# A change to a kernel

A Trainium2 kernel in raw Bass. Each change is traced through the code before it is run; then its result is given, and at the end why.

## The inputs

From the reference program:

~~~python
kernel_name = 'mk_flamingo_gated_d4_seqx_r8_2d7bed'
~~~

The reference program's inputs, by name, type and shape:

~~~text
x: float32 [128, 64, 128]
ctx_1024: float32 [128, 64, 128]
mask_BxS2_bf0: bool [128, 64]
g_xattn: float32 [4]
g_ffn: float32 [4]
L0_xattn_Wq: float32 [128, 8]
L0_xattn_bq: float32 [8]
L0_xattn_Wout: float32 [128, 128]
L0_xattn_bout: float32 [128]
L0_ffn_rhs: float32 [128, 128]
L1_xattn_Wq: float32 [128, 128]
L1_xattn_bq: float32 [128]
L1_xattn_Wk: float32 [128, 128]
L1_xattn_bk: float32 [128]
L1_xattn_Wv: float32 [128, 128]
L1_xattn_bv: float32 [128]
L1_xattn_Wo: float32 [128, 128]
L1_xattn_bo: float32 [128]
L1_ffn_weight: float32 [128, 128]
L2_ffn_w_gate: float32 [512, 128]
L2_ffn_w_up: float32 [512, 128]
L2_ffn_w_down: float32 [128, 512]
L3_xattn_Wq: float32 [128, 128]
L3_xattn_bq: float32 [128]
L3_xattn_Wk: float32 [128, 128]
L3_xattn_bk: float32 [128]
L3_xattn_Wv: float32 [128, 128]
L3_xattn_bv: float32 [128]
L3_xattn_Wo: float32 [128, 128]
L3_xattn_bo: float32 [128]
L3_ffn_q_w: float32 [1024, 128]
L3_ffn_k_w: float32 [1024, 128]
L3_ffn_v_w: float32 [64, 128, 128]
L3_ffn_o_w: float32 [64, 128, 128]
L3_ffn_sel_v_w: float32 [64, 128]
L3_ffn_sel_o_w: float32 [64, 128]
L3_ffn_route_scale: float32 [1]
~~~

## The kernel

This version passes the check below. Parts that the changes do not touch are left out, as marked.

~~~python
from contextlib import ExitStack, contextmanager
import numpy as np
import concourse.bass as bass
from concourse import mybir
ALU = mybir.AluOpType
ACT = mybir.ActivationFunctionType
F32 = mybir.dt.float32
F32R = mybir.dt.float32r
BF16 = mybir.dt.bfloat16
U8 = mybir.dt.uint8
AX = mybir.AxisListType
P = 128
B, S, D = 128, 64, 128
TILES = B * S // P
# ... lines 15 to 17 left out
SH, SE = 8, 8
# ... lines 19 to 23 left out
def straight(stages, bufs=2, tiles=TILES):
    for t in range(tiles + max(lag for lag, _ in stages)):
        for lag, step in stages:
            if 0 <= t - lag < tiles:
                step(t - lag, (t - lag) % bufs, (t - lag) // bufs)
def first(i, n):
    return isinstance(i, int) and i < n
def wait_alone(eng, *waits):
    if not all(isinstance(value, int) for _, value in waits):
        for _, value in waits:
            eng.lower_val(value)
        eng.wait_ge(waits[0][0], 1)
    for sem, value in waits:
# ... lines 37 to 39 left out
    ident = np.eye(P, dtype=np.float32)
# ... lines 41 to 63 left out
class Core:
# ... lines 65 to 69 left out
    def scope(self):
        outer, self.stack = self.stack, ExitStack()
        outer_sems, self.scope_sems = self.scope_sems, []
        try:
            with self.stack:
                yield
                if self.scope_sems:
                    self.nc.clear_and_free_semaphores(self.scope_sems)
                    self.nc.all_engine_barrier()
        finally:
            self.stack, self.scope_sems = outer, outer_sems
    def sb(self, name, shape, dt=F32):
        return self.stack.enter_context(self.nc.sbuf_tensor(name, list(shape), dt))
    def psum(self, name, shape, dt=F32):
        bank = 1024 if dt == BF16 else 512
        size = int(np.prod(shape[1:]))
        t = self.stack.enter_context(self.nc.psum_tensor("ps_" + name, [P, -(-size // bank) * bank], dt))
        view = t[0:shape[0], 0:size]
        if len(shape) == 3:
            view = view.rearrange("p (a b) -> p a b", a=shape[1])
        if len(shape) == 4:
            view = view.rearrange("p (a b c) -> p a b c", a=shape[1], b=shape[2])
        return view
    def sem(self, name):
        self.scope_sems.append(self.nc.alloc_semaphore(name=name))
        return self.scope_sems[-1]
    def sems(self, prefix, *names):
        return {n: self.sem(f"{prefix}_{n}") for n in names}
def col(ap1d):
    return ap1d.rearrange("(p a) -> p a", a=1)
def on_all(ap1d, n):
    return ap1d.rearrange("(a n) -> a n", a=1).broadcast_to([P, n])
# ... lines 102 to 107 left out
        C[name] = k.sb("c_" + name, shape)
    C["gates"] = k.sb("gates", [P, 8])
    C["ones"] = k.sb("ones", [P, P])
    C["ident16"] = k.sb("ident16", [P, P], BF16)
    C["minus_half"] = k.sb("minus_half", [P, 1])
    raw = k.sb("gates_raw", [P, 8])
# ... lines 114 to 116 left out
        def _(sp):
            for name in ("ident", "half_heads", "quarter_heads", "half_mask"):
                sp.dma_start(C[name][:], A["c_" + name]).then_inc(q["loaded"], 16)
            sp.dma_start(raw[:, 0:4], on_all(A["g_xattn"], 4)).then_inc(q["loaded"], 16)
            sp.dma_start(raw[:, 4:8], on_all(A["g_ffn"], 4)).then_inc(q["loaded"], 16)
        @block.scalar
        def _(act):
            act.wait_ge(q["loaded"], 96)
            act.activation(C["gates"][:], raw[:], ACT.Tanh).then_inc(q["tanh"], 1)
        @block.vector
        def _(dve):
            dve.memset(C["ones"][:], 1.0).then_inc(q["set"], 1)
            dve.memset(C["minus_half"][:], -0.5).then_inc(q["set"], 1)
            dve.wait_ge(q["loaded"], 96)
            dve.tensor_copy(C["ident16"][:], C["ident"][:]).then_inc(q["set"], 1)
def turn(k, prefix, pairs, ident, dt, scales=None):
    nc = k.nc
    with k.scope():
        ps = [k.psum(f"{prefix}_ps{n}", [P, P], dt) for n in range(2)]
# ... lines 136 to 138 left out
            def _(pe):
                for n, (_, src) in enumerate(pairs):
                    if n >= 2:
                        pe.wait_ge(q["kept"], n - 1)
                    pe.transpose(ps[n % 2][:], src, ident).then_inc(q["turned"], 1)
            @block.vector
            def _(dve):
                for n, (dst, _) in enumerate(pairs):
                    dve.wait_ge(q["turned"], n + 1)
                    dve.tensor_copy(dst, ps[n % 2][:]).then_inc(q["kept"], 1)
# ... lines 149 to 187 left out
        small = {n: k.sb("l0_" + n, [P, 4, N]) for n in ("var", "rstd", "nmr")}
# ... lines 189 to 205 left out
            def at(g, s, r):
                if g % U == U - 1:
                    step(g // U, g // U % 2)
# ... lines 209 to 224 left out
            def _(pool):
                def rstd(g, s, r):
                    pool.wait_ge(q["var_eps"], g + 1)
                    if g >= 4:
                        pool.wait_ge(q["xhat"], N * (g - 3))
                    pool.tensor_tensor(small["rstd"][:, s], small["var"][:, s], C["minus_half"][:].broadcast_to([P, N]),
                                       ALU.pow).then_inc(q["rstd"], 1)
                straight([(0, rstd)], 4, groups)
# ... lines 233 to 343 left out
        small = k.sb("lag_small", [P, 4])
# ... lines 345 to 351 left out
        ps_w = [k.psum(f"lag_w{n}", [P, D]) for n in range(2)]
        ps_o = [k.psum(f"lag_o{n}", [P, TILES, 4]) for n in range(2)]
# ... lines 354 to 392 left out
            def _(act):
                act.preload_act_table(ACT.Exp)
                act.wait_ge(q["d"], MAX_KNOWN)
                act.activation(w2[:, 1], corr[:], ACT.Exp, bias=small[:, 0:1]).then_inc(q["exp"], 1)
# ... lines 397 to 427 left out
                    link(dve.tensor_scalar(OUT0[:, half], ps_o[half], bout[:], C["gates"][:, 0:1],
                                           ALU.add, ALU.mult))
def prepare_weights(k, A, W):
# ... lines 431 to 444 left out
    C = W["C"]
    NB = 1 + 4 + 4 + 4
    with k.scope():
        raw = k.sb("pq_raw", [P, NB, P])
# ... lines 449 to 464 left out
        ps_w = k.psum("pa_turn", [P, 4, D])
# ... lines 466 to 518 left out
                link(dve.tensor_scalar(diag[:], C["ident"][:], amax[:, 1:2], C["gates"][:, 4:5], ALU.mult, ALU.mult))
# ... lines 520 to 537 left out
                    dve.tensor_scalar(bv_wide[:, n], C["ones"][:], bv[:, n:n + 1], None, ALU.mult).then_inc(q["wide"], 1)
                dve.wait_ge(q["turned"], 1)
                for n, m in enumerate("qkvo"):
                    dve.tensor_copy(W[f"at1_{m}"][:], ps_w[:, n]).then_inc(q["kept"], 1)
# ... lines 542 to 547 left out
                    dve.tensor_scalar(W[f"at{layer}_bias"][:], bo[:, n], gate, None, ALU.mult).then_inc(q["scaled"], 1)
                    dve.tensor_scalar(W[f"at{layer}_o"][:], W[f"at{layer}_o"][:], gate, None, ALU.mult).then_inc(q["scaled"], 1)
# ... lines 550 to 586 left out
        for lag, step in steps:
            if 0 <= slot - lag < count:
                step(slot - lag, (slot - lag) % GROUP_BUFS)
def feed_forward_int(k, A, C, W, X, layer, OUT0):
# ... lines 591 to 593 left out
    N, NB = GROUP, GROUP_BUFS
# ... lines 595 to 600 left out
        small = {n: k.sb(f"{name}_{n}", [P, NB, N]) for n in ("var", "rstd", "nmr", "amax", "scale", "inv", "out_scale")}
# ... lines 602 to 742 left out
def softmax_attention(k, A, C, W, X, CT, layer, out=None):
    nc = k.nc
    W = {n: W[f"at{layer}_{n}"] for n in ("q", "k", "v", "o", "bias", "bq", "bk")}
# ... lines 746 to 750 left out
    last = lambda v: min(v, TILES)
    with k.scope():
        stats = k.sb(name + "_stats", [P, 2 * N, 6])
        mv = k.sb(name + "_mv", [P, 4, N, 2])
        small = {n: k.sb(f"{name}_{n}", [P, 4, N]) for n in ("var", "rstd", "nmr")}
# ... lines 756 to 767 left out
        if masked:
            causal = k.sb(name + "_causal", [P, S])
            padding = k.sb(name + "_padding", [P, TILES, S], U8)
            mask = k.sb(name + "_mask", [P, TILES, S])
# ... lines 772 to 783 stand in the diff
        def by_group(step):
            def at(i, s, r):
                if i % N == N - 1:
                    step(i // N, i // N % 4)
            return at
# ... lines 789 to 792 left out
        with nc.Block() as block:
            @block.sync
            def _(sp):
# ... lines 796 to 801 left out
                def store(i, s, r):
# ... lines 803 to 809 left out
            def _(pool):
# ... lines 811 to 819 left out
                def centre(i, s, r):
# ... lines 821 to 832 left out
                stages = [(10, centre)] if masked else []
                straight(stages + [(7, add_bias), (1, by_group(rstd)), (8, widen)], NS)
            @block.vector
            def _(dve):
                for s in range(NS):
                    dve.tensor_copy(val_wide[:, s, :, :, HD], C["half_mask"][:].unsqueeze(1).broadcast_to([P, HEADS, 2]))\
                        .then_inc(q["ones"], 1)
                def build_mask(i, s, r):
                    if i % CHUNK == 0:
                        if i == 0:
                            dve.wait_ge(q["consts"], 48)
                        dve.scalar_tensor_tensor(out=mask[:, i:i + CHUNK], in0=padding[:, i:i + CHUNK], scalar=NEG,
                                                 in1=causal[:].unsqueeze(1).broadcast_to([P, CHUNK, S]),
# ... lines 846 to 851 stand in the diff
                    dve.wait_ge(q["pv"], i + 1)
# ... lines 853 to 856 left out
                    dve.tensor_tensor(heads_out[:, s].rearrange("p (h d) -> p h d", h=HEADS), pv[:, :, 0:HD],
                                      rsum[:, s].unsqueeze(2).broadcast_to([P, HEADS, HD]), ALU.mult)\
                        .then_inc(q["heads"], 1)
                def read_scores(i, s, r):
# ... lines 861 to 871 left out
                def centre(i, s, r):
# ... lines 873 to 881 left out
                def place_values(i, s, r):
# ... lines 883 to 890 left out
                def negated_mean(g, s):
# ... lines 892 to 896 left out
                def moments(i, s, r):
                    dve.bn_stats(stats[:, i % (2 * N)], X[:, i]).then_inc(q["stats"], 1)
                def aggregate(i, s, r):
                    dve.wait_ge(q["stats"], i + 1)
                    dve.bn_aggr(mv[:, i // N % 4, i % N], stats[:, i % (2 * N)]).then_inc(q["moments"], 1)
# ... lines 902 to 909 stand in the diff
                act.preload_act_table(ACT.Exp)
                def norm(i, s, r):
# ... lines 912 to 915 left out
                    act.activation(xhat[:, s], X[:, i], ACT.Identity, bias=small["nmr"][:, g, i % N:i % N + 1],
# ... lines 917 to 922 stand in the diff
                def keep_probs(part):
                    def step(i, s, r):
                        act.wait_ge(q["p_turned"], 2 * i + part + 1)
                        if i >= NS:
                            act.wait_ge(q["pv"], i - NS + 1)
                        act.activation(probs_T[:, s, part * HALF // 2:(part + 1) * HALF // 2], ps_t, ACT.Copy)\
                            .then_inc(q["p_kept"], 1)
# ... lines 930 to 941 left out
                def keep_x(i, s, r):
# ... lines 943 to 945 left out
                    act.activation(xT[:, s], ps_a[:, 0], ACT.Copy).then_inc(q["xT"], 1)
                straight([(13, keep_heads), (8, keep_q), (11, keep_probs(0)), (6, norm), (11, keep_probs(1)), (7, keep_x),
                          (10, exp)], NS)
            @block.tensor
            def _(pe):
# ... lines 951 to 958 stand in the diff
                    pe.wait_ge(q["heads"], i + 1)
# ... lines 960 to 973 stand in the diff
                                          probs_T[:, s, j, b * S:(b + 1) * S],
# ... lines 975 to 978 left out
                    def step(i, s, r):
                        pe.wait_ge(q["exp"], i + 1)
                        if 2 * i + part:
                            pe.wait_ge(q["p_kept"], 2 * i + part)
                        for n in range(HALF // 2):
                            j = part * HALF // 2 + n
                            m = pe.transpose(ps_t[:, n], probs[:, s, 2 * j:2 * j + 2].rearrange("p h k -> p (h k)"),
                                             C["ident"][:])
                        m.then_inc(q["p_turned"], 1)
# ... lines 988 to 1013 left out
                def turn_x(i, s, r):
                    pe.wait_ge(q["xhat"], i + 1)
                    if i:
# ... lines 1017 to 1022 stand in the diff
def retention(k, A, C, X):
# ... lines 1024 to 1027 left out
    with k.scope():
# ... lines 1029 to 1032 left out
        small = {n: k.sb("re_" + n, [P, 4, N]) for n in ("var", "rstd", "nmr")}
# ... lines 1034 to 1047 left out
        ps_o = [k.psum(f"re_o{n}", [P, D]) for n in range(2)]
# ... lines 1049 to 1053 left out
        def by_group(step):
            def at(i, s, r):
                if i % N == N - 1:
                    step(i // N, i // N % 4, i // N % 2)
            return at
# ... lines 1059 to 1154 left out
                    dve.scalar_tensor_tensor(out=X[:, i], in0=ps_o[s % 2], scalar=C["gates"][:, 2:3], in1=X[:, i],
                                             op0=ALU.mult, op1=ALU.add).then_inc(q["x"], 1)
# ... lines 1157 to 1181 left out
                    def step(g, s, b):
                        act.wait_ge(q["q_turned"], g + 1)
                        if g >= 2:
                            act.wait_ge(q["scores"], N * (g - 1))
                        for j in range(lo, lo + HALF // 2):
                            act.activation(q_wide[:, b, :, j], ps_q, ACT.Copy, scale=C["half_heads"][:, j:j + 1])\
                                .then_inc(q["wide"], 1)
# ... lines 1189 to 1251 left out
def feed_forward_gated(k, A, C, W, X):
# ... lines 1253 to 1255 left out
    with k.scope():
# ... lines 1257 to 1277 left out
        def by_group(step):
            def at(i, s, r):
                if i % N == N - 1:
                    step(i // N, i // N % NG, i // N % 2)
            return at
        with nc.Block() as block:
# ... lines 1284 to 1371 left out
            def _(act):
# ... lines 1373 to 1396 left out
                def normalise(g, s, b):
# ... lines 1398 to 1413 left out
            def _(pe):
# ... lines 1415 to 1435 left out
                def turn_x(g, s, b):
# ... lines 1437 to 1439 left out
                    for n in range(N):
                        m = pe.transpose(ps_x[:, n], x_shifted[:, b, n], C["ident"][:])
# ... lines 1442 to 1511 stand in the diff
    if kind == "v":
        if not first(t, 2):
            return "o", t - 2, h + SH - back
        return None if t == 0 else ("v", 0, h + SH - back)
    if isinstance(t, int) and t == TILES - 1:
        return "o", t - 1, h + SH - back
# ... lines 1518 to 1525 stand in the diff
        xT = k.sb("sw_xT", [P, 2, P])
        xT_high = k.sb("sw_xT_high", [P, 2, P], F32R)
        xT_low = k.sb("sw_xT_low", [P, 2, P], F32R)
# ... lines 1529 to 1536 left out
        ctx_low = k.sb("sw_ctx_low", [P, 2, SH, 2, S], F32R)
        scaled = k.sb("sw_scaled", [P, 4, HALF_E, P])
        v_part = k.sb("sw_v_part", [P, SH, 2, P])
        v_pair = k.sb("sw_v_pair", [P, 2, 2, P])
        v = k.sb("sw_v", [P, SH, P])
        o_part = k.sb("sw_o_part", [P, 2, 2, P])
        o_rest = k.sb("sw_o_rest", [P, HALF_E, P])
        o_pair = k.sb("sw_o_pair", [P, 2, 2, P])
# ... lines 1545 to 1556 left out
        ps_a = [k.psum(f"sw_a{n}", [P, HALF_E, P]) for n in range(2)]
        ps_w = [k.psum(f"sw_w{n}", [P, 512]) for n in range(2)]
        ps_s = k.psum("sw_s", [P, SH, S])
        ps_m = k.psum("sw_m", [P, 2, P])
        q = k.sems("sw", *LN_SEMS, "place", "zeros", "x_turned", "xT", "xT_high", "xT_low", "logits", "decays",
                   "ranked", "u", "uT", "scores", "top", "shift", "exp", "p_turned", "p_kept", "rsum",
                   "ctx", "ctx_high", "ctx_low", "v", "v_paired", "o_first", "o_added", "o_paired", "o_half", "y")
        a_made = {n: k.sem("sw_a_made_" + n) for n in "vo"}
        d_made = {n: k.sem("sw_d_made_" + n) for n in "vo"}
        d_mixed = {n: k.sem("sw_d_mixed_" + n) for n in "vo"}
        a_scaled = {n: k.sem("sw_a_scaled_" + n) for n in "vo"}
        pooled = {n: k.sem("sw_pooled_" + n) for n in "vo"}
# ... lines 1569 to 1577 stand in the diff
                def fetch(i, s, rd):
                    if not first(i, 2):
                        sp.wait_ge(q["xhat"], i - 1)
                    tile_in(x[:, s], i).then_inc(x_loaded[s], 16)
                def fetch_residual(i, s, rd):
                    if not first(i, 2):
                        sp.wait_ge(d_mixed["o"], 32 * (i - 2) + 1)
                    tile_in(x_res[:, s], i).then_inc(res_loaded[s], 16)
# ... lines 1586 to 1592 stand in the diff
            def _(pool):
                def rstd(i, s, rd):
# ... lines 1595 to 1602 left out
                    def step(i, s, rd):
                        u = SH * i + h
                        pool.wait_ge(a_scaled["v"], 4 * u + 4)
                        pool.wait_ge(d_mixed["v"], 4 * u + 4)
                        pool.tensor_tensor(v_pair[:, h % 2], v_part[:, h], scaled[:, h % 4, 2:4], ALU.add)\
                            .then_inc(pooled["v"], 1)
                        pool.wait_ge(pooled["v"], u + 1)
                        if h == 0 and not first(i, 1):
                            pool.wait_ge(q["ctx"], 2 * i)
                        pool.tensor_tensor(v[:, h], v_pair[:, h % 2, 0], v_pair[:, h % 2, 1], ALU.add).then_inc(q["v"], 1)
                    return step
                def add_o(h):
                    def step(i, s, rd):
                        if h == 0:
                            return
# ... lines 1618 to 1624 stand in the diff
                            pool.wait_ge(q["o_half"], u + 1)
                            pool.tensor_tensor(o_rest[:, 2:4], scaled[:, 0, 2:4], scaled[:, 1, 2:4], ALU.add)\
                                .then_inc(pooled["o"], 2)
                        else:
                            pool.wait_ge(pooled["o"], u)
                            pool.tensor_tensor(o_rest[:, 0:2], o_rest[:, 0:2], scaled[:, h % 4, 0:2], ALU.add)\
                                .then_inc(q["o_half"], 1)
                            pool.wait_ge(q["o_half"], u + 1)
# ... lines 1633 to 1635 left out
                def finish(i, s, rd):
                    pool.wait_ge(pooled["o"], SH * i + SH)
                    pool.wait_ge(d_mixed["o"], 32 * i + 32)
                    pool.tensor_tensor(o_pair[:, 0], o_rest[:, 0:2], o_rest[:, 2:4], ALU.add).then_inc(q["o_paired"], 1)
                    pool.wait_ge(q["o_paired"], 2 * i + 1)
                    pool.tensor_tensor(o_pair[:, 1], o_pair[:, 0], o_part[:, s], ALU.add).then_inc(q["o_paired"], 1)
                    pool.wait_ge(q["o_paired"], 2 * i + 2)
# ... lines 1643 to 1651 stand in the diff
                def scale(kind, h):
                    gates = gate_v if kind == "v" else gate_o
# ... lines 1654 to 1659 stand in the diff
                        if before is not None:
                            act.wait_ge(pooled[before[0]], SH * before[1] + before[2] + 1)
                        for e in range(HALF_E):
                            act.activation(scaled[:, h % 4, e], ps_a[h % 2][:, e], ACT.Copy,
                                           scale=gates[:, s, h, HALF_E + e:HALF_E + e + 1]).then_inc(a_scaled[kind], 1)
# ... lines 1665 to 1685 left out
                    def step(i, s, rd):
                        act.wait_ge(q["u"], 2 * i + n + 1)
                        if n == 0 and not first(i, 1):
                            act.wait_ge(q["scores"], i)
                        act.activation(uT[:, 4 * n:4 * n + 4], ps_w[n].rearrange("p (h t) -> p h t", h=4), ACT.Copy)\
                            .then_inc(q["uT"], 1)
                    return step
                def keep_ctx(b):
                    def step(i, s, rd):
                        act.wait_ge(q["ctx"], 2 * i + b + 1)
                        if b == 0 and not first(i, 2):
                            act.wait_ge(d_made["o"], SH * (i - 1))
                        act.activation(ctx_high[:, s, :, b], ps_w[b].rearrange("p (h t) -> p h t", h=SH), ACT.Copy)\
                            .then_inc(q["ctx_high"], 1)
                    return step
                def exp_scores(i, s, rd, lo):
                    act.wait_ge(q["shift"], i + 1)
                    if lo == 0 and not first(i, 2):
                        act.wait_ge(q["p_turned"], 2 * (i - 1))
# ... lines 1705 to 1721 stand in the diff
                    def step(i, s, rd):
                        ln_moment(dve, q, L, x[:, s], i, s, (x_loaded[s], 16 * rd + 16), n)
                    return step
                def norm(i, s, rd):
                    ln_xhat(dve, q, L, x[:, s], i, s, q["x_turned"])
                def sums(n):
                    def step(i, s, rd):
                        dve.wait_ge(q["exp"], SH * i + SH) if n == 0 else dve.wait_ge(q["rsum"], 3 * i + n)
                        if n == 0:
                            ins = dve.reciprocal(rsum[:, 0], total[:, s])
                        elif n == 1:
                            ins = dve.tensor_tensor(rsum[:, 1], rsum[:, 0], norm16[:, s, SH:], ALU.mult)
                        else:
                            ins = dve.tensor_tensor(gate_o[:, s], chosen[:, s, SH:],
                                                    rsum[:, 1].unsqueeze(2).broadcast_to([P, SH, SE]), ALU.mult)
                        ins.then_inc(q["rsum"], 1)
                    return step
                def mix(kind, h, half):
                    gates = gate_v if kind == "v" else gate_o
# ... lines 1741 to 1764 left out
                def route(n):
                    def step(i, s, rd):
                        ops = [
# ... lines 1768 to 1781 left out
                            lambda: dve.tensor_tensor(r["sel"][:], r["sel1"][:], r["sel2"][:], ALU.add),
                            lambda: dve.tensor_tensor(chosen[:, s], r["p"][:], r["sel"][:], ALU.mult),
                            lambda: dve.tensor_tensor(rm["sum"][:], rm["m1"][:], rm["m2"][:], ALU.add),
# ... lines 1785 to 1788 left out
                            lambda: dve.tensor_tensor(gate_v[:, s], chosen[:, s, 0:SH],
                                                      norm16[:, s, 0:SH].unsqueeze(2).broadcast_to([P, SH, SE]), ALU.mult),
                        ]
# ... lines 1792 to 1797 stand in the diff
                            dve.wait_ge(a_scaled["v"], 32 * (i - 1))
                        ops[n]().then_inc(q["ranked"], 1)
                    return step
                def low_ctx(b):
                    def step(i, s, rd):
                        dve.wait_ge(q["ctx_high"], 2 * i + b + 1)
                        dve.tensor_tensor(ctx_low[:, s, :, b], ps_w[b].rearrange("p (h t) -> p h t", h=SH),
                                          ctx_high[:, s, :, b].bitcast(F32), ALU.subtract).then_inc(q["ctx_low"], 1)
# ... lines 1806 to 1817 left out
                between = {
                    "v": [[], [], [(2, sums(0))], [(2, sums(1))], [(2, sums(2))], [], *R[0:5], R[5] + R[6], R[7],
                          R[8] + R[9], R[10], R[11]],
                    "o": [R[12], R[13] + R[14], R[15] + R[16], [(1, peak)], [(1, shifts)], R[17], R[18],
# ... lines 1822 to 1831 stand in the diff
                def unit(kind, h):
# ... lines 1833 to 1841 stand in the diff
                            lhs = {n: c[:, s, h].rearrange("p b t -> p (b t)") for n, c in (("high", ctx_high), ("low", ctx_low))}
                        w = W[kind]
                        for bank, experts, freed, made in ((ps_a[h % 2], slice(HALF_E, SE), a_scaled, a_made[kind]),
                                                           (ps_d[h % 2], slice(0, HALF_E), d_mixed, d_made[kind])):
                            waits = ready + ([] if before is None else [(freed[before[0]], n)])
                            ready = []
# ... lines 1848 to 1853 left out
                def turn_x(i, s, rd):
# ... lines 1855 to 1857 left out
                    pe.transpose(ps_m[:, 0], L["xhat"][:, s], C["ident"][:]).then_inc(q["x_turned"], 1)
                def turn_probs(i, s, rd, lo):
                    wait_alone(pe, (q["exp"], SH * i + SH))
                    for h in range(lo, lo + 4):
                        for b in range(2):
                            t = slice(b * S, (b + 1) * S)
# ... lines 1864 to 1876 stand in the diff
                                          start=True, stop=True)
                        m.then_inc(q["u"], 1)
# ... lines 1879 to 1890 left out
                def scores(i, s, rd):
                    waits = [(q["uT"], 2 * i + 2)]
                    if not first(i, 1):
                        waits.append((q["p_kept"], i))
                    wait_alone(pe, *waits)
                    for b in range(2):
# ... lines 1897 to 1902 stand in the diff
                stages += [vs[5], (1, pair_keys(1)), vs[6], vs[7], os[0], (1, scores), os[1], (2, context)]
                stages += os[2:]
                straight(stages)
def program(nc, A, out):
    k = Core(nc)
    C, W = {}, {}
# ... lines 1909 to 1930 left out
def kernel(**inputs):
# ... lines 1932 to 1934 left out
    arrays, A = {}, {}
# ... lines 1936 to 1940 left out
    for name, a in arrays.items():
        A[name] = nc.dram_tensor("in_" + name, a.shape, mybir.dt.from_np(a.dtype), kind="ExternalInput").ap()
# ... lines 1943 to 1948 left out
~~~

## The check

Each version is built for the chip and then run in the instruction-level simulator with its race detector on. The run must end, and the outputs must be finite and agree with the reference within bounds. A version can fail by a data race, a semaphore race, a deadlock, NaN or inf, wrong values, a read of memory that it has not written, or a refusal by the build. The simulator fills memory that was never written with NaN and refuses most reads of bytes that still belong to an earlier tile.

## Change 1, to the kernel above

~~~diff
--- before.py
+++ after.py
@@ -772,12 +772,12 @@
             raw = k.sb(name + "_raw", [P, NS, HEADS, S])
         ps_s = k.psum(name + "_scores", [P, 4, 512])[:, :, 0:QUARTER * S].rearrange("p r (j s) -> p r j s", j=QUARTER)
         ps_t = k.psum(name + "_turned", [P, HALF // 2, P])
-        ps_a = k.psum(name + "_a", [P, 2, P])
+        ps_a = k.psum(name + "_a", [P, 3, P])
         ps_qkv = k.psum(name + "_qkv", [P, 3, P])
         ps_v = ps_qkv[:, 2]
         ps_o = k.psum(name + "_o", [P, 512])
         pv = ps_o[:, 0:HEADS * (HD + 1)].rearrange("p (h d) -> p h d", h=HEADS)
-        out_ps = ps_o[:, 256:256 + D]
+        out_ps = ps_a[:, 2]
         q = k.sems(name, "stats", "moments", "var_eps", "rstd", "nmr", "xhat", "consts", "x_turned", "xT", "proj", "qT", "keyT",
                    "key", "val", "ones", "scores", "mask", "masked", "top", "centred", "exp", "p_turned", "p_kept", "pv",
                    "rsum", "heads", "h_turned", "h_kept", "out", "x", "biased", "stored")
@@ -846,6 +846,7 @@
                                                  op0=ALU.mult, op1=ALU.min).then_inc(q["mask"], 1)
                 def final(i, s, r):
                     dve.wait_ge(q["out"], i + 1)
+                    dve.wait_ge(q["h_kept"], last(i + 2))
                     dve.wait_ge(q["biased"], i + 1)
                     dve.tensor_tensor(tile_of(X, i), out_ps, tile_of(X, i), ALU.add).then_inc(q["x"], 1)
                 def normalise(i, s, r):
@@ -902,8 +903,8 @@
                 def variance(g, s):
                     dve.wait_ge(q["moments"], N * g + N)
                     dve.tensor_scalar(small["var"][:, s], mv[:, s, :, 1], EPS, None, ALU.add).then_inc(q["var_eps"], 1)
-                stages = [(10, read_scores), (14, final), (10, centre), (2, by_group(negated_mean)), (0, moments),
-                          (1, aggregate), (1, by_group(variance)), (8, place_values), (12, normalise)]
+                stages = [(10, read_scores), (10, centre), (14, final), (2, by_group(negated_mean)), (0, moments),
+                          (1, aggregate), (1, by_group(variance)), (12, normalise), (8, place_values)]
                 straight(([(7, build_mask)] if masked else []) + stages, NS)
             @block.scalar
             def _(act):
@@ -917,6 +918,8 @@
                                    scale=small["rstd"][:, g, i % N:i % N + 1]).then_inc(q["xhat"], 1)
                 def keep_heads(i, s, r):
                     act.wait_ge(q["h_turned"], i + 1)
+                    if i:
+                        act.wait_ge(q["out"], i)
                     if i >= NS:
                         act.wait_ge(q["out"], i - NS + 1)
                     act.activation(heads_T[:, s], ps_a[:, 1], ACT.Copy).then_inc(q["h_kept"], 1)
@@ -951,8 +954,7 @@
                 pe.wait_ge(q["ones"], NS)
                 def output(i, s, r):
                     pe.wait_ge(q["h_kept"], i + 1)
-                    pe.wait_ge(q["heads"], last(i + 2))
-                    if i == TILES - 1:
+                    if i:
                         pe.wait_ge(q["x"], i)
                     pe.matmul(out_ps, heads_T[:, s], W["o"][:], start=True, stop=True).then_inc(q["out"], 1)
                 def turn_heads(i, s, r):
@@ -960,14 +962,13 @@
                     pe.wait_ge(q["xT"], last(i + 6))
                     if i + 6 > TILES:
                         pe.wait_ge(q["h_kept"], i)
+                        pe.wait_ge(q["x"], i - 1)
                     pe.transpose(ps_a[:, 1], heads_out[:, s], C["ident"][:]).then_inc(q["h_turned"], 1)
                 def weigh(i, s, r):
                     pe.wait_ge(q["p_kept"], 2 * i + 2)
                     pe.wait_ge(q["val"], i + 1)
-                    if i >= 2:
-                        pe.wait_ge(q["x"], i - 1)
-                    elif i == 1:
-                        pe.wait_ge(q["heads"], 1)
+                    if i:
+                        pe.wait_ge(q["heads"], i)
                     for j in range(HALF):
                         for b in range(2):
                             m = pe.matmul(ps_o[b * S:(b + 1) * S, 2 * j * (HD + 1):2 * (j + 1) * (HD + 1)],
@@ -1017,6 +1018,8 @@
                         pe.wait_ge(q["xT"], i)
                     if i >= 6:
                         pe.wait_ge(q["h_kept"], i - 5)
+                    if i >= 7:
+                        pe.wait_ge(q["x"], i - 6)
                     pe.transpose(ps_a[:, 0], xhat[:, s], C["ident"][:]).then_inc(q["x_turned"], 1)
                 straight([(13, turn_heads), (14, output), (8, project), (11, turn_probs(0)), (12, weigh), (11, turn_probs(1)),
                           (7, turn_x), (9, scores)], NS)
@@ -1442,70 +1445,8 @@
                     m.then_inc(q["x_turned"], 1)
                 straight([(11, gate_up), (15, turn_h), (16, down), (6, by_group(turn_x))], 8)
 HALF_E = SE // 2
-RANK = 20
-def prepare_switch(k, A, C):
-    nc = k.nc
-    W = {}
-    for n in ("v", "o"):
-        W[n] = {part: k.sb(f"sw_{n}_{part}", [P, SH, SE, P], F32R) for part in ("high", "low")}
-    W["pair"] = k.sb("sw_pair", [P, SH, P])
-    W["sel"] = k.sb("sw_sel", [P, P])
-    W["route"] = k.sb("sw_route", [P, 2, SH])
-    with k.scope():
-        raw = k.sb("swp_raw", [P, 2, SH, P])
-        sel = k.sb("swp_sel", [P, P])
-        staged = k.sb("swp_staged", [P, 3, 2, SE, P])
-        rs = k.sb("swp_rs", [P, 1])
-        ps = [k.psum(f"swp_pair{n}", [P, 4, P]) for n in range(2)]
-        ps_sel = k.psum("swp_sel", [P, P])
-        q = k.sems("swp", "small", "pair_ps", "sel_ps", "kept", "high", "low")
-        weights_in = [k.sem(f"swp_weights_in{n}") for n in range(SH)]
-        with nc.Block() as block:
-            @block.sync
-            def _(sp):
-                for n, m in enumerate(("q_w", "k_w")):
-                    sp.dma_start(raw[:, n], A[f"L3_ffn_{m}"].rearrange("(h p) d -> p h d", p=P)).then_inc(q["small"], 16)
-                for n, m in enumerate(("sel_v_w", "sel_o_w")):
-                    sp.dma_start(sel[n * S:(n + 1) * S], A[f"L3_ffn_{m}"]).then_inc(q["small"], 16)
-                sp.dma_start(rs[:], on_all(A["L3_ffn_route_scale"], 1)).then_inc(q["small"], 16)
-                for h in range(SH):
-                    if h >= 3:
-                        sp.wait_ge(q["low"], 2 * (h - 2))
-                    for m, n in enumerate(("v", "o")):
-                        src = A[f"L3_ffn_{n}_w"][h * SE:(h + 1) * SE].rearrange("e i o -> i e o")
-                        sp.dma_start(staged[:, h % 3, m], src).then_inc(weights_in[h], 16)
-            @block.tensor
-            def _(pe):
-                pe.wait_ge(q["small"], 80)
-                for h in range(SH):
-                    m = pe.matmul(ps[h // 4][:, h % 4], raw[:, 1, h], raw[:, 0, h], start=True, stop=True)
-                m.then_inc(q["pair_ps"], 1)
-                pe.transpose(ps_sel, sel[:], C["ident"][:]).then_inc(q["sel_ps"], 1)
-            @block.scalar
-            def _(act):
-                act.preload_act_table(ACT.Exp)
-                for h in range(SH):
-                    act.wait_ge(weights_in[h], 32)
-                    for m, n in enumerate(("v", "o")):
-                        act.activation(W[n]["high"][:, h], staged[:, h % 3, m], ACT.Copy).then_inc(q["high"], 1)
-            @block.vector
-            def _(dve):
-                dve.wait_ge(q["pair_ps"], 1)
-                for n in range(2):
-                    dve.tensor_copy(W["pair"][:, 4 * n:4 * n + 4], ps[n]).then_inc(q["kept"], 1)
-                dve.wait_ge(q["sel_ps"], 1)
-                dve.tensor_copy(W["sel"][:], ps_sel).then_inc(q["kept"], 1)
-                ones = C["ones"][:, 0:SH]
-                dve.tensor_scalar(W["route"][:, 0], ones, rs[:], None, ALU.mult).then_inc(q["kept"], 1)
-                dve.tensor_scalar(W["route"][:, 1], ones, rs[:], C["gates"][:, 7:8], ALU.mult, ALU.mult)\
-                    .then_inc(q["kept"], 1)
-                for h in range(SH):
-                    for m, n in enumerate(("v", "o")):
-                        dve.wait_ge(q["high"], 2 * h + m + 1)
-                        dve.tensor_tensor(W[n]["low"][:, h], staged[:, h % 3, m], W[n]["high"][:, h].bitcast(F32),
-                                          ALU.subtract)\
-                            .then_inc(q["low"], 1)
-    return W
+RANK, ROUTED = 20, 18
+POOL_SPLITS = (1, 4, 6)
 def unit_before(kind, t, h, back):
     if h >= back:
         return kind, t, h - back
@@ -1518,8 +1459,15 @@
     return "v", t + 1, h + SH - back
 def switch_attention(k, A, C, x_in, out):
     nc = k.nc
-    W = prepare_switch(k, A, C)
+    W = {}
     with k.scope():
+        for n in ("v", "o"):
+            W[n] = {part: k.sb(f"sw_{n}_{part}", [P, SH, SE, P], F32R) for part in ("high", "low")}
+        W["pair"] = k.sb("sw_pair", [P, SH, P])
+        W["sel"] = k.sb("sw_sel", [P, P])
+        W["route"] = k.sb("sw_route", [P, 2, SH])
+        route_scale = k.sb("sw_route_scale", [P, 1])
+        spare = k.sb("sw_spare", [P, HALF_E, P])
         L = ln_buffers(k, "sw")
         x = k.sb("sw_x", [P, 2, P])
         x_res = k.sb("sw_x_res", [P, 2, P])
@@ -1569,9 +1517,36 @@
         x_loaded = [k.sem(f"sw_x_loaded{n}") for n in range(2)]
         res_loaded = [k.sem(f"sw_res_loaded{n}") for n in range(2)]
         stored = [k.sem(f"sw_stored{n}") for n in range(2)]
+        raw_pair = scaled[:].rearrange("p (m a) e d -> p m (a e) d", m=2)
+        raw_sel = y[:, 0]
+        raw_v = [v_part[:, 0:4].rearrange("p h b d -> p (h b) d"), v_part[:, 4:8].rearrange("p h b d -> p (h b) d"), v[:],
+                 scaled[:, 0:2].rearrange("p a e d -> p (a e) d"), scaled[:, 2:4].rearrange("p a e d -> p (a e) d")]
+        raw_o = [o_part[:].rearrange("p a b d -> p (a b) d"), o_pair[:].rearrange("p a b d -> p (a b) d"), o_rest[:],
+                 spare[:]]
+        prep = k.sems("sw_prep", "keys", "small", "pair_ps", "sel_ps", "kept", "route")
+        raw_in = {n: [k.sem(f"sw_raw_in_{n}{h}") for h in range(len(raw))] for n, raw in (("v", raw_v), ("o", raw_o))}
+        high = {n: k.sem("sw_high_" + n) for n in "vo"}
+        low = {n: k.sem("sw_low_" + n) for n in "vo"}
+        low_pool = k.sem("sw_low_pool")
+        def o_half(w, p):
+            return w[:, p // 2, p % 2 * HALF_E:(p % 2 + 1) * HALF_E]
+        def low_v_done(h):
+            if h in POOL_SPLITS:
+                return low_pool, POOL_SPLITS.index(h) + 1
+            return low["v"], h + 1 - sum(p < h for p in POOL_SPLITS)
+        def only_first(step):
+            def at(i, s, rd):
+                if i == 0:
+                    step()
+            return at
         with nc.Block() as block:
             @block.sync
             def _(sp):
+                for n, m in enumerate(("q_w", "k_w")):
+                    sp.dma_start(raw_pair[:, n], A[f"L3_ffn_{m}"].rearrange("(h p) d -> p h d", p=P)).then_inc(prep["keys"], 16)
+                for n, m in enumerate(("sel_v_w", "sel_o_w")):
+                    sp.dma_start(raw_sel[n * S:(n + 1) * S], A[f"L3_ffn_{m}"]).then_inc(prep["small"], 16)
+                sp.dma_start(route_scale[:], on_all(A["L3_ffn_route_scale"], 1)).then_inc(prep["small"], 16)
                 sp.dma_start(place[:], A["c_place"].rearrange("p (g e) -> p g e", e=SE)).then_inc(q["place"], 16)
                 def tile_in(dst, i):
                     return sp.dma_start(dst, x_in[bass.ds(i, 1)].rearrange("a p d -> (a p) d"))
@@ -1586,7 +1561,24 @@
                 def store(i, s, rd):
                     sp.wait_ge(q["y"], i + 1)
                     sp.dma_start(out[bass.ds(i, 1)].rearrange("a p d -> (a p) d"), y[:, s]).then_inc(stored[s], 16)
-                straight([(0, fetch), (2, fetch_residual), (4, store)])
+                def fetch_v():
+                    for h in range(SH):
+                        if h == 3:
+                            sp.wait_ge(prep["pair_ps"], 1)
+                        if h >= 5:
+                            sp.wait_ge(*low_v_done(h - 5))
+                        src = A["L3_ffn_v_w"][h * SE:(h + 1) * SE].rearrange("e i o -> i e o")
+                        sp.dma_start(raw_v[h % 5], src).then_inc(raw_in["v"][h % 5], 16)
+                def fetch_o(lo, hi):
+                    def step():
+                        for p in range(lo, hi):
+                            if p >= 4:
+                                sp.wait_ge(low["o"], p - 3)
+                            src = A["L3_ffn_o_w"][p * HALF_E:(p + 1) * HALF_E].rearrange("e i o -> i e o")
+                            sp.dma_start(raw_o[p % 4], src).then_inc(raw_in["o"][p % 4], 16)
+                    return step
+                straight([(0, fetch), (1, only_first(fetch_v)), (1, only_first(fetch_o(0, 4))), (2, fetch_residual),
+                          (2, only_first(fetch_o(4, 10))), (3, only_first(fetch_o(10, 16))), (4, store)])
                 for s in range(2):
                     sp.wait_ge(stored[s], 16 * TILES // 2)
             @block.gpsimd
@@ -1618,7 +1610,9 @@
                         u = SH * i + h
                         pool.wait_ge(a_scaled["o"], 4 * u + 4)
                         if h == 1:
-                            if not first(i, 1):
+                            if i == 0:
+                                pool.wait_ge(low["o"], 2 * SH)
+                            else:
                                 pool.wait_ge(q["o_paired"], 2 * i)
                             pool.tensor_tensor(o_rest[:, 0:2], scaled[:, 0, 0:2], scaled[:, 1, 0:2], ALU.add)\
                                 .then_inc(q["o_half"], 2)
@@ -1643,9 +1637,15 @@
                     if not first(i, 2):
                         pool.wait_ge(stored[s], 16 * rd)
                     pool.tensor_tensor(y[:, s], o_pair[:, 1, 0], o_pair[:, 1, 1], ALU.add).then_inc(q["y"], 1)
+                def low_v(h):
+                    def step():
+                        pool.wait_ge(high["v"], h + 1)
+                        pool.tensor_tensor(W["v"]["low"][:, h], raw_v[h % 5], W["v"]["high"][:, h].bitcast(F32), ALU.subtract)\
+                            .then_inc(low_pool, 1)
+                    return only_first(step)
                 stages = [(2, add_v(0)), (2, add_v(1)), (1, low_x), (4, finish)] + [(2, add_v(h)) for h in range(2, SH)]
                 stages += [(3, add_o(h)) for h in range(6)] + [(0, rstd)] + [(3, add_o(h)) for h in range(6, SH)]
-                straight(stages)
+                straight(stages + [(1, low_v(h)) for h in POOL_SPLITS])
             @block.scalar
             def _(act):
                 act.preload_act_table(ACT.Exp)
@@ -1654,6 +1654,9 @@
                     def step(i, s, rd):
                         u = SH * i + h
                         act.wait_ge(a_made[kind], u + 1)
+                        if i == 0 and h == 0 and kind == "v":
+                            act.wait_ge(*low_v_done(4))
+                            act.wait_ge(*low_v_done(7))
                         if h == 0:
                             act.wait_ge(q["ranked"], RANK * i + RANK) if kind == "v" else act.wait_ge(q["rsum"], 3 * i + 3)
                         before = unit_before(kind, i, h, 4)
@@ -1705,17 +1708,53 @@
                     for h in range(lo, lo + 2):
                         act.activation(probs[:, s, h], ps_s[:, h], ACT.Exp, bias=shift[:, s, h:h + 1],
                                        scale=float(P) ** -0.5, accum_out=total[:, s, h:h + 1]).then_inc(q["exp"], 1)
+                def round_v(h):
+                    def step():
+                        act.wait_ge(raw_in["v"][h % 5], 16 * (h // 5) + 16)
+                        act.activation(W["v"]["high"][:, h], raw_v[h % 5], ACT.Copy).then_inc(high["v"], 1)
+                    return only_first(step)
+                def round_o(p):
+                    def step():
+                        act.wait_ge(raw_in["o"][p % 4], 16 * (p // 4) + 16)
+                        act.activation(o_half(W["o"]["high"], p), raw_o[p % 4], ACT.Copy).then_inc(high["o"], 1)
+                    return only_first(step)
                 exps = [(1, lambda i, s, rd, lo=lo: exp_scores(i, s, rd, lo)) for lo in range(0, SH, 2)]
                 vs, os = ([(lag, scale(kind, h)) for h in range(SH)] for kind, lag in (("v", 2), ("o", 3)))
                 stages = vs[:2] + [(1, keep_x)] + vs[2:4] + [(1, exp_logits), (2, keep_probs)] + vs[4:6]
                 stages += [(1, keep_u(0)), vs[6], (1, keep_u(1)), vs[7]] + os[:3] + [(2, keep_ctx(0)), os[3], exps[0]]
                 stages += [os[4], (2, keep_ctx(1)), os[5], exps[1], os[6], exps[2], os[7], exps[3]]
-                straight(stages)
+                stages = [step for st in stages for step in
+                          ([st, (2, round_o(vs.index(st))), (3, round_o(SH + vs.index(st)))] if st in vs else [st])]
+                straight(stages + [(1, round_v(h)) for h in range(SH)])
             @block.vector
             def _(dve):
                 dve.memset(zeros[:], 0.0).then_inc(q["zeros"], 1)
                 dve.wait_ge(q["zeros"], 1)
                 dve.wait_ge(q["place"], 16)
+                dve.wait_ge(prep["small"], 48)
+                ones = C["ones"][:, 0:SH]
+                dve.tensor_scalar(W["route"][:, 0], ones, route_scale[:], None, ALU.mult).then_inc(prep["route"], 1)
+                dve.tensor_scalar(W["route"][:, 1], ones, route_scale[:], C["gates"][:, 7:8], ALU.mult, ALU.mult)\
+                    .then_inc(prep["route"], 1)
+                dve.wait_ge(prep["sel_ps"], 1)
+                dve.tensor_copy(W["sel"][:], ps_m[:, 1]).then_inc(prep["kept"], 1)
+                def keep_pairs():
+                    dve.wait_ge(prep["pair_ps"], 1)
+                    for n in range(2):
+                        dve.tensor_copy(W["pair"][:, 4 * n:4 * n + 4], ps_w[n].rearrange("p (h t) -> p h t", h=4))\
+                            .then_inc(prep["kept"], 1)
+                def low_v(h):
+                    def step():
+                        dve.wait_ge(high["v"], h + 1)
+                        dve.tensor_tensor(W["v"]["low"][:, h], raw_v[h % 5], W["v"]["high"][:, h].bitcast(F32), ALU.subtract)\
+                            .then_inc(low["v"], 1)
+                    return only_first(step)
+                def low_o(p):
+                    def step():
+                        dve.wait_ge(high["o"], p + 1)
+                        dve.tensor_tensor(o_half(W["o"]["low"], p), raw_o[p % 4], o_half(W["o"]["high"], p).bitcast(F32),
+                                          ALU.subtract).then_inc(low["o"], 1)
+                    return only_first(step)
                 def wide(ap):
                     return ap.unsqueeze(2).broadcast_to([P, 2 * SH, SE])
                 def front(n):
@@ -1792,6 +1831,9 @@
                         assert len(ops) == RANK
                         if n == 0:
                             dve.wait_ge(q["decays"], i + 1)
+                        elif n == ROUTED and i == 0:
+                            dve.wait_ge(prep["route"], 2)
+                            dve.wait_ge(q["ranked"], RANK * i + n)
                         else:
                             dve.wait_ge(q["ranked"], RANK * i + n)
                         if n == RANK - 1 and not first(i, 2):
@@ -1822,10 +1864,13 @@
                           [(2, low_ctx(0))], [(0, front(0))], R[19] + [(0, front(1))], [(0, front(2))],
                           [(2, low_ctx(1))], [], [], [], []],
                 }
-                stages = [(1, norm)]
+                stages = [(1, norm), (1, only_first(keep_pairs))]
                 for kind in "vo":
                     for n, side in enumerate(between[kind]):
                         stages += [mixes[kind, n // 2][n % 2], *side]
+                        if kind == "v" and n % 2:
+                            stages += [(2, low_o(n // 2)), (3, low_o(SH + n // 2))]
+                stages += [(1, low_v(h)) for h in range(SH) if h not in POOL_SPLITS]
                 straight(stages)
             @block.tensor
             def _(pe):
@@ -1833,9 +1878,9 @@
                     def step(i, s, rd):
                         before = unit_before(kind, i, h, 2)
                         n = None if before is None else 4 * (SH * before[1] + before[2] + 1)
-                        ready = []
+                        ready = [low_v_done(h) if kind == "v" else (low["o"], 2 * h + 2)] if i == 0 else []
                         if h == 0:
-                            ready = [(q["xT_low"], i + 1)] if kind == "v" else [(q["ctx_low"], 2 * i + 2)]
+                            ready.append((q["xT_low"], i + 1) if kind == "v" else (q["ctx_low"], 2 * i + 2))
                         if kind == "v":
                             lhs = {"high": xT_high[:, s], "low": xT_low[:, s]}
                         else:
@@ -1864,13 +1909,17 @@
                             m = pe.matmul(ps_s[t, h], probs[t, s, h], C["ident"][t, t], start=True, stop=True)
                     m.then_inc(q["p_turned"], 1)
                 def logits(i, s, rd):
+                    if i == 0:
+                        pe.wait_ge(prep["kept"], 1)
                     pe.wait_ge(q["xT_high"], i + 1)
                     pe.matmul(ps_m[:, 1], xT[:, s], W["sel"][:], start=True, stop=True).then_inc(q["logits"], 1)
                 def pair_keys(n):
                     def step(i, s, rd):
-                        if not first(i, 2):
+                        if i == 0:
+                            pe.wait_ge(prep["kept"], 2 + n)
+                        elif not first(i, 2):
                             pe.wait_ge(q["ctx_low"], 2 * (i - 2) + n + 1)
-                        elif i == 1:
+                        else:
                             pe.wait_ge(q["uT"], 1 + n)
                         for h in range(4):
                             m = pe.matmul(ps_w[n][:, h * P:(h + 1) * P], W["pair"][:, 4 * n + h], xT[:, s],
@@ -1897,6 +1946,13 @@
                         t = slice(b * S, (b + 1) * S)
                         m = pe.matmul(ps_s[t], xT[:, s, t], uT[:, :, t], start=True, stop=True)
                     m.then_inc(q["scores"], 1)
+                pe.wait_ge(prep["small"], 48)
+                pe.transpose(ps_m[:, 1], raw_sel, C["ident"][:]).then_inc(prep["sel_ps"], 1)
+                pe.wait_ge(prep["keys"], 32)
+                for h in range(SH):
+                    m = pe.matmul(ps_w[h // 4][:, h % 4 * P:(h % 4 + 1) * P], raw_pair[:, 1, h], raw_pair[:, 0, h],
+                                  start=True, stop=True)
+                m.then_inc(prep["pair_ps"], 1)
                 vs, os = ([(lag, unit(kind, h)) for h in range(SH)] for kind, lag in (("v", 2), ("o", 3)))
                 turns = [(2, lambda i, s, rd, lo=lo: turn_probs(i, s, rd, lo)) for lo in (0, 4)]
                 stages = vs[:2] + [(1, turn_x), turns[0], vs[2], turns[1], (1, logits), vs[3], vs[4], (1, pair_keys(0))]
~~~

### Trace

1. Hunks in order.
 - Attention: `ps_a` grows to `[P, 3, P]`, and `out_ps` moves from `ps_o` to `ps_a[:, 2]`.
 - `final` also waits `h_kept`; DVE order changes (`final` after `centre`, `place_values` last); `keep_heads` waits `out`.
 - PE: `output`, `turn_heads`, `weigh` and `turn_x` exchange `heads` waits for `x` waits.
 - Switch layer: `prepare_switch` goes. Its weight loading enters the main block and stages raw weights in `scaled`, `v_part`, `v`, `y`, `o_part`, `o_pair`, `o_rest` and the new `spare`.
 - New semaphores: `prep`, `raw_in`, `high`, `low`, `low_pool`. New steps run on SP, Pool, ACT, DVE and PE.

2. Bank of `ps_a`: 3·128 fp32 = 1536 bytes, still one bank. The Trainium skill's PSUM page makes any two engines on one bank and quadrant at once a collision, so PE, ACT and DVE must alternate. TILES = 64. PE order around head tile h is T(h)=`turn_heads`, O(h-1)=`output`, X(h+6)=`turn_x`.
 - Does T(h) meet a reader? It waits `xT` >= h+6, so `keep_x(h+5)` is done. X(h+5) before it waited `h_kept` >= h and `x` >= h-1. For h=2, X(7) waited `x` >= 1.
 - O(h-1) waits `h_kept` >= h and `x` >= h-1. Could `keep_heads(h)` read at that moment? `act.wait_ge(q["out"], i)` holds it until O(h-1) is complete.
 - `final(h-1)` waits `out` >= h and `h_kept` >= h+1, so it follows that ACT read. X(h+6) waits `h_kept` >= h+1 and `x` >= h, so it follows both.

3. Ends of that chain. First: T(0) needs `xT` >= 6; X(6) waits `h_kept` >= 1; T(1), O(0), then `keep_heads(1)` on `out` >= 1, `final(0)` on `h_kept` >= 2, X(7) on `x` >= 1. Last: T(59) onward has 59+6 > 64 and waits `h_kept` >= i, `x` >= i-1; T(58) follows X(63), which waits. O(63) waits `h_kept` >= 64 and `x` >= 63; `final(63)` waits `last(65)` = 64. Every pair is ordered.

4. Does it deadlock? At time t with h=t-13, O(h-1) needs `final(h-2)`, which DVE does at t-1. `final(h-1)` at t needs `keep_heads(h)`, first on ACT at t, which needs only T(h) and O(h-1). X(h+6) then needs `final(h-1)`; in front of it on DVE stand `read_scores(t-10)` and `centre(t-10)`, fed by scores of t-1. `normalise(t-12)` needs `weigh(t-12)`, which is before X on PE and needs probabilities kept at t-1 and `heads` >= i from t-1. No cycle appears in the printed lines.

5. `ps_o` now holds only `pv`. `weigh(i)` waits `heads` >= i, so `normalise(i-1)` has read it. The removed waits guarded the moved `out_ps`.

6. Switch shapes. `raw_pair` is `scaled` [P,4,4,P] as [P,2,8,P]. `raw_v` slots hold 8·128 each and `raw_o` slots 4·128 each, matching the DMA sources. `o_half(w, p)` covers head p//2, half p%2, matching `p * HALF_E` rows. The DVE order 0,2,3,5,7 gives `low["v"]` 1..5, and `low_v_done` yields 1,2,3,4,5 for these; Pool 1,4,6 gives 1,2,3. Consistent.

7. PE preparation: `small` is 3·16 = 48, `keys` 32. The selector transpose goes to `ps_m[:, 1]`, copied by DVE before its stages. `turn_x(0)` into the same bank takes the `xhat` that DVE produces after that copy; its own wait line is left out. `logits` waits `kept` >= 1. `pair_keys(n)` waits `kept` >= 2+n, so bank `ps_w[n]` is already read. `raw_sel` in `y[:, 0]` is overwritten only in `finish(0)`, far downstream of PE.

8. Slot reuse. SP waits `pair_ps` before h=3, so the `scaled` slots are free. h=5,6,7 wait `low_v_done(0)`, (1), (2) = `low["v"]` 1, `low_pool` 1, `low["v"]` 2, each implying the ACT read. On v slots 0 to 2 the `raw_in` waits are 16 then 32, the second DMA issued after the first was consumed. For o, p >= 4 waits `low["o"]` >= p-3. No semaphore is met by two DMAs in flight.

9. When do the real owners take these bytes?
 - `scaled`: `scale("v", 0)` waits `low_v_done(4)` and `low_v_done(7)` = `low["v"]` 5.
 - `v`: Pool's `add_v(0)` waits `a_scaled["v"]`, hence the same.
 - `o_rest` and `o_pair`: Pool waits `low["o"]` >= 16 at h==1; `finish` comes later.
 - `o_part` (slot 0, last read by `low_o(12)`): DVE `mix` for o follows `low_o(12)` behind DVE's own waits on later DVE instructions, such as the `ranked` waits of `route`, and every ACT rounding precedes its `low_o`.

10. The remaining owner is `v_part`: slot 0 is `v_part[:, 0:4]`, and `v_part[:, 4:8]` is slot 1, holding h=6, which Pool splits. Can DVE `mix("v", 4)` write `v_part[:, 4]` while Pool reads? Of the low parts, the unit on PE waits only `low_pool` 2. The mix body is left out. Pool adds only `scaled[:, h % 4, 2:4]` for v, so experts 0:2 of `scaled` must be taken by that mix, which requires scale(v,4). That scale waits `pooled["v"]` >= 1 through `unit_before`, and `add_v(0)` stands after `low_v(6)` on Pool; the Trainium skill gives GpSimd as FIFO per core, and each core owns its partitions. On that reading the overlap closes.

11. Liveness of the switch start. At t=1 SP fetches v and blocks on low parts; the DVE, ACT and Pool parts stand at the end of t=1 and need only t=1 data. In t=2, `round_o(j)` follows `vs[j]`, `low_o(j)` follows mix j; fetch p=9 needs `low["o"]` 6. In t=3, p=15 needs 12, given by `low_o(11)`. `between["v"]` has 16 entries, so all 16 low parts occur. o units wait 2h+2 <= 16, ahead of them on DVE. Pool's wait for 16 stands after all `add_v`. SP's `fetch(3)` needs `xhat` 2, from t=2.

12. `prep["route"]` is waited at op 18; the op that reads `W["route"]` is in left-out lines. Space grows by about 2 KiB for `spare`; the total cannot be formed. Pool's subtract reads and writes SBUF only, legal for it.

13. Forecast: no failure follows. The riskiest new access is Pool's `low_v(6)` read against DVE's `v_part` write, closed by scale(v,4) waiting `pooled["v"]`; in attention it is the shared `ps_a` bank, closed by `act.wait_ge(q["out"], i)` and the `x` waits. A pass is expected, with the left-out mix lines as the residual risk.

Verdict before the run: it passes the check (chance of passing: 80 in 100).

### Result

The version passed the check. It also gave the right result on a Trainium2 chip.

## Why change 1 passed

A near version failed with a data race:

~~~text
PsumBankConflict: PSUM bank conflict (core 0): Activation READ(ps_at1_a) and the earlier PE WRITE(ps_at1_a) both use PSUM bank 5, partitions 0-31, and nothing orders them: the earlier instruction is PE instruction #656 and engine Activation is only synchronized with PE instructions through #655.
Prior Instruction I-6279 :  PE Matmult wait:S[at1_h_kept]>=1 out=[dt.float32@ps_at1_a_set+256:[[512, 128], [1, 128]]] in=[dt.float32@w1_o_set:[[128, 128], [1, 128]], dt.float32@at1_heads_T_set:[[512, 128], [1, 128]]] start_tensor_calc=True stop_tensor_calc=True tile_size=(128, 128) tile_position=(0, 0)  update:S[at1_out]++1
[cut]
~~~

From that version to this one:

~~~diff
--- before.py
+++ after.py
@@ -847,4 +847,5 @@
                 def final(i, s, r):
                     dve.wait_ge(q["out"], i + 1)
+                    dve.wait_ge(q["h_kept"], last(i + 2))
                     dve.wait_ge(q["biased"], i + 1)
                     dve.tensor_tensor(tile_of(X, i), out_ps, tile_of(X, i), ALU.add).then_inc(q["x"], 1)
@@ -918,4 +919,6 @@
                 def keep_heads(i, s, r):
                     act.wait_ge(q["h_turned"], i + 1)
+                    if i:
+                        act.wait_ge(q["out"], i)
                     if i >= NS:
                         act.wait_ge(q["out"], i - NS + 1)
~~~

The change moves `out_ps` into `ps_a[:, 2]`. One bank then holds the turned x tile, the turned heads and the output product, and PE, Activation and DVE all use it. The Trainium skill's PSUM page makes two engines on one bank and quadrant a collision even at disjoint columns, so order per bank is needed.

The tightest place is PE's `turn_heads` followed at once by `output`. `keep_heads(i)` waits `h_turned` >= i+1, which is complete before `output(i-1)` is. For i below NS the near version had no more than that; from i = NS it had only the older `out` >= i-NS+1 wait. Its message shows a PE matmul waiting `at1_h_kept` >= 1 and writing at offset 256, so `output(0)`, instruction #656, with Activation synchronised only through #655. The message does not print the reader; it is likely `keep_heads(1)`, reading `ps_a[:, 1]`. `act.wait_ge(q["out"], i)` makes that read follow #656.

With that line alone, `final(i)` on DVE and `keep_heads(i+1)` on Activation would both start from `out` >= i+1. `dve.wait_ge(q["h_kept"], last(i + 2))` puts DVE second (that pair alone: not run). PE's next writers are held by the `x` waits: `output(i)` by `x` >= i, and `turn_x(i)` by `h_kept` >= i-5 and, from i = 7, `x` >= i-6.

The trace in hindsight. The forecast was right, and by the right cause. Step 2 decided it: it asked whether `keep_heads(h)` could read during `output(h-1)` and closed that with `act.wait_ge(q["out"], i)`, the pair the near version's message likely reports. Recounted: 3·128·4 = 1536 bytes, 64 tiles, `last(65)` = 64, `low["v"]` 1 to 5, sixteen `between["v"]` entries. Two sentences are false as written, without effect on the verdict. Step 1 says that all four PE steps exchange `heads` waits for `x` waits: only `output` does; `weigh` goes the other way, from `x` to `heads`, and `turn_heads` and `turn_x` only gain an `x` wait. Step 8 says that no semaphore is met by two DMAs in flight: that holds for `raw_in`, but `prep["keys"]` takes two DMAs and `prep["small"]` three at once, which is safe because the waits are for the full sums of 32 and 48.

Step 10 rested on an inferred body of `mix`, step 7 on an unseen wait in `turn_x`, and step 12 on unseen `route` operations and an unformed space total. The pass settles that the build fits and, in the simulator, that no race was reported on `v_part`; it does not show which line orders that pair.

To carry over. When a matmul output is moved into a PSUM bank that other engines already read, pair every access in the bank across engines, disjoint columns and reader against reader included, and find the wait that orders each pair.
